# Phase-A tail hand-off: stores of the second-last block's h half and of the last x1 block, redistributed between the Activation and SP queues

A Trainium2 kernel in raw Bass, reviewed for correctness before it was run.

## The reference

~~~python
import numpy as np
import jax
import jax.numpy as jnp
def _softmax(x, axis=-1):
    return jax.nn.softmax(x, axis=axis)
def _gelu(x):
    return jax.nn.gelu(x, approximate=True)
def _silu(x):
    return jax.nn.silu(x)
def _sigmoid(x):
    return jax.nn.sigmoid(x)
def _layernorm(x, axis=-1, eps=1e-05):
    m = jnp.mean(x, axis=axis, keepdims=True)
    v = jnp.var(x, axis=axis, keepdims=True)
    return (x - m) / jnp.sqrt(v + eps)
def _scatter_add(tgt, idx, src, axis=0):
    return tgt.at[idx].add(src)
def _segment_sum(src, seg, n):
    return jax.ops.segment_sum(src, seg, n)
kernel_name = 'mk_adaln_ffn_d2_seqx_r4_659ede'
def setup_inputs(seed: int=0):
    np.random.seed(seed)
    _w = jnp.asarray
    def _rec_inputs():
        import jax
        import jax.numpy as jnp
        _rk = jax.random.key(seed)
        x = -7.109e-05 + 0.9999 * jax.random.normal(jax.random.fold_in(_rk, 1), (64, 64, 512), jnp.float32)
        _lenS = 64 - jax.random.randint(jax.random.fold_in(_rk, 7), (64,), 0, max(1, 64 // 4) + 1, jnp.int32)
        _lenS2 = 64 - jax.random.randint(jax.random.fold_in(_rk, 8), (64,), 0, max(1, 64 // 4) + 1, jnp.int32)
        itok_B_0_7 = jax.random.randint(jax.random.fold_in(_rk, 11), (64,), 0, 8, jnp.int32)
        itok_B_0_6 = jax.random.randint(jax.random.fold_in(_rk, 12), (64,), 0, 7, jnp.int32)
        return (x, itok_B_0_7, itok_B_0_6)
    x, itok_B_0_7, itok_B_0_6 = _rec_inputs()
    def _L0_cond_setup():
        import jax, jax.numpy as jnp
        import numpy as np
        B, C, D, T, N_SUBJECTS = (128, 64, 64, 512, 8)
        key = jax.random.key(seed)
        kx, ks, kw = jax.random.split(key, 3)
        x = jax.random.normal(kx, (B, C, T), dtype=jnp.float32)
        subjects = jax.random.randint(ks, (B,), 0, N_SUBJECTS, dtype=jnp.int64)
        weights = jax.random.normal(kw, (N_SUBJECTS, C, D), dtype=jnp.float32) * (1.0 / C ** 0.5)
        return {'x': x, 'subjects': subjects, 'weights': weights}
    _L0_cond_all = _L0_cond_setup()
    _L0_cond_in = {k: v for k, v in _L0_cond_all.items() if k in ('weights',)}
    del _L0_cond_all
    def _L0_ffn_setup():
        import jax, jax.numpy as jnp
        import numpy as np
        GROUP_SIZE = 64
        def ternary_quant(w_fp32, g=GROUP_SIZE):
            w = w_fp32.astype(jnp.bfloat16)
            w_g = w.reshape(-1, g)
            scale = jnp.clip(jnp.mean(jnp.abs(w_g), axis=-1, keepdims=True), 1e-08, None)
            q = jnp.clip(jnp.round(w_g / scale), -1, 1)
            w_hat = (q * scale).reshape(w.shape)
            return w + jax.lax.stop_gradient(w_hat - w)
        def rms_norm(x):
            eps = jnp.finfo(x.dtype).eps.astype(jnp.float32)
            xf = x.astype(jnp.float32)
            inv = jax.lax.rsqrt(jnp.mean(xf * xf, axis=-1, keepdims=True) + eps)
            return (xf * inv).astype(x.dtype)
        key = jax.random.key(seed)
        k1, k2, k3 = jax.random.split(key, 3)
        B, S, D = (2, 512, 512)
        H = 4 * D
        x = jax.random.normal(k1, (B, S, D), dtype=jnp.float32).astype(jnp.bfloat16)
        w_gate_up = jax.random.normal(k2, (2 * H, D), dtype=jnp.float32) * 0.02
        w_proj = jax.random.normal(k3, (D, H), dtype=jnp.float32) * 0.02
        return {'x': x, 'w_gate_up': w_gate_up, 'w_proj': w_proj}
    _L0_ffn_all = _L0_ffn_setup()
    _L0_ffn_in = {k: v for k, v in _L0_ffn_all.items() if k in ('w_gate_up', 'w_proj')}
    del _L0_ffn_all
    def _L1_cond_setup():
        import jax, jax.numpy as jnp
        import numpy as np
        B, T, D_IN, D_OUT = (16, 512, 512, 512)
        N_ADAPTERS, RANK = (8, 16)
        key = jax.random.key(seed)
        k_x, k_w, k_a, k_b, k_s, k_idx = jax.random.split(key, 6)
        x = jax.random.normal(k_x, (B, T, D_IN), dtype=jnp.float32)
        W = jax.random.normal(k_w, (D_OUT, D_IN), dtype=jnp.float32) * (1.0 / np.sqrt(D_IN))
        A = jax.random.normal(k_a, (N_ADAPTERS, RANK, D_IN), dtype=jnp.float32) * 0.02
        Bm = jax.random.normal(k_b, (N_ADAPTERS, D_OUT, RANK), dtype=jnp.float32) * 0.02
        scalings = jnp.ones((N_ADAPTERS,), dtype=jnp.float32)
        adapter_idx = jax.random.randint(k_idx, (B,), 0, N_ADAPTERS, dtype=jnp.int32)
        return {'x': x, 'W': W, 'A': A, 'Bm': Bm, 'scalings': scalings, 'adapter_idx': adapter_idx}
    _L1_cond_all = _L1_cond_setup()
    _L1_cond_in = {k: v for k, v in _L1_cond_all.items() if k in ('W', 'A', 'Bm', 'scalings')}
    del _L1_cond_all
    def _L1_ffn_setup():
        import jax, jax.numpy as jnp
        import numpy as np
        TOP_K = 2
        key = jax.random.key(seed)
        k1, k2, k3, k4, k5 = jax.random.split(key, 5)
        B, S, H, O, E = (2, 256, 512, 512, 8)
        hidden_states = jax.random.normal(k1, (B, S, H), dtype=jnp.float32)
        router_w = jax.random.normal(k2, (O * E, H), dtype=jnp.float32) * 0.02
        router_b = jnp.zeros((O * E,), dtype=jnp.float32)
        expert_w = jax.random.normal(k3, (E, O, H), dtype=jnp.float32) * 0.02
        expert_b = jnp.zeros((E, O), dtype=jnp.float32)
        return {'hidden_states': hidden_states, 'router_w': router_w, 'router_b': router_b, 'expert_w': expert_w, 'expert_b': expert_b}
    _L1_ffn_all = _L1_ffn_setup()
    _L1_ffn_in = {k: v for k, v in _L1_ffn_all.items() if k in ('router_w', 'router_b', 'expert_w', 'expert_b')}
    del _L1_ffn_all
    return {'x': x, 'itok_B_0_7': itok_B_0_7, 'itok_B_0_6': itok_B_0_6, 'L0_cond_weights': _L0_cond_in['weights'], 'L0_ffn_w_gate_up': _L0_ffn_in['w_gate_up'], 'L0_ffn_w_proj': _L0_ffn_in['w_proj'], 'L1_cond_W': _L1_cond_in['W'], 'L1_cond_A': _L1_cond_in['A'], 'L1_cond_Bm': _L1_cond_in['Bm'], 'L1_cond_scalings': _L1_cond_in['scalings'], 'L1_ffn_router_w': _L1_ffn_in['router_w'], 'L1_ffn_router_b': _L1_ffn_in['router_b'], 'L1_ffn_expert_w': _L1_ffn_in['expert_w'], 'L1_ffn_expert_b': _L1_ffn_in['expert_b']}
def reference(x, itok_B_0_7, itok_B_0_6, L0_cond_weights, L0_ffn_w_gate_up, L0_ffn_w_proj, L1_cond_W, L1_cond_A, L1_cond_Bm, L1_cond_scalings, L1_ffn_router_w, L1_ffn_router_b, L1_ffn_expert_w, L1_ffn_expert_b):
    import jax
    import jax.numpy as jnp
    def _L0_cond_ref(x, subjects, weights):
        import jax, jax.numpy as jnp
        import numpy as np
        B, C, D, T, N_SUBJECTS = (128, 64, 64, 512, 8)
        w = weights[subjects]
        out = jnp.einsum('bct,bcd->bdt', x, w)
        return out
    def _L0_ffn_ref(x, w_gate_up, w_proj):
        import jax, jax.numpy as jnp
        import numpy as np
        GROUP_SIZE = 64
        def ternary_quant(w_fp32, g=GROUP_SIZE):
            w = w_fp32.astype(jnp.bfloat16)
            w_g = w.reshape(-1, g)
            scale = jnp.clip(jnp.mean(jnp.abs(w_g), axis=-1, keepdims=True), 1e-08, None)
            q = jnp.clip(jnp.round(w_g / scale), -1, 1)
            w_hat = (q * scale).reshape(w.shape)
            return w + jax.lax.stop_gradient(w_hat - w)
        def rms_norm(x):
            eps = jnp.finfo(x.dtype).eps.astype(jnp.float32)
            xf = x.astype(jnp.float32)
            inv = jax.lax.rsqrt(jnp.mean(xf * xf, axis=-1, keepdims=True) + eps)
            return (xf * inv).astype(x.dtype)
        wq_gu = ternary_quant(w_gate_up)
        gu = jnp.einsum('bsd,hd->bsh', x, wq_gu)
        gate, up = jnp.split(gu, 2, axis=-1)
        h = jax.nn.silu(gate) * up
        hn = rms_norm(h)
        wq_p = ternary_quant(w_proj)
        return jnp.einsum('bsh,dh->bsd', hn, wq_p)
    def _L1_cond_ref(x, W, A, Bm, scalings, adapter_idx):
        import jax, jax.numpy as jnp
        import numpy as np
        B, T, D_IN, D_OUT = (16, 512, 512, 512)
        N_ADAPTERS, RANK = (8, 16)
        H = jnp.einsum('btd,od->bto', x, W)
        A_b = A[adapter_idx]
        B_b = Bm[adapter_idx]
        s_b = scalings[adapter_idx]
        xa = jnp.einsum('btd,brd->btr', x, A_b)
        delta = jnp.einsum('btr,bor->bto', xa, B_b)
        delta = jax.lax.stop_gradient(delta * s_b[:, None, None])
        return H + delta
    def _L1_ffn_ref(hidden_states, router_w, router_b, expert_w, expert_b):
        import jax, jax.numpy as jnp
        import numpy as np
        TOP_K = 2
        B, S, H = hidden_states.shape
        E, O, _ = expert_w.shape
        T = B * S
        h = hidden_states.reshape(T, H)
        logits = (h @ router_w.T + router_b).reshape(T, O, E)
        probs = jax.nn.softmax(logits.astype(jnp.float32), axis=-1)
        w, sel = jax.lax.top_k(probs, TOP_K)
        w = w / jnp.sum(w, axis=-1, keepdims=True)
        w = w.astype(h.dtype)
        t_idx = jnp.arange(T)[:, None, None]
        c = jnp.zeros((T, E), dtype=h.dtype).at[t_idx, sel].add(w)
        expert_out = jnp.einsum('th,eoh->teo', h, expert_w) + expert_b[None, :, :]
        final = jnp.einsum('te,teo->to', c, expert_out)
        return final.reshape(B, S, O)
    x = x + _L0_ffn_ref(_L0_cond_ref(x, itok_B_0_7, L0_cond_weights), L0_ffn_w_gate_up, L0_ffn_w_proj)
    x = x + _L1_ffn_ref(_L1_cond_ref(x, L1_cond_W, L1_cond_A, L1_cond_Bm, L1_cond_scalings, itok_B_0_6), L1_ffn_router_w, L1_ffn_router_b, L1_ffn_expert_w, L1_ffn_expert_b)
    return x
_drawn_inputs = setup_inputs
def setup_inputs(seed=0):
    import zlib
    import numpy as np
    out = dict(_drawn_inputs(seed))
    spreads = {'L1_cond_scalings': (1.0, 0.2),
     'L1_ffn_router_b': (0.0, 0.1),
     'L1_ffn_expert_b': (0.0, 0.1)}
    factors = {}
    for name, (base, spread) in spreads.items():
        noise = np.random.default_rng([zlib.crc32(name.encode()), seed]).standard_normal(out[name].shape)
        drawn = base * np.exp(spread * noise) if base else spread * noise
        out[name] = jnp.asarray(drawn.astype(out[name].dtype))
    for name, factor in factors.items():
        out[name] = (out[name] * factor).astype(out[name].dtype)
    return out
~~~

## The kernel before

This version passed the check below.

Parts that the change does not touch are left out, as marked.

~~~python
from contextlib import ExitStack
import concourse.bass as bass
from concourse import mybir
F32 = mybir.dt.float32
F32R = mybir.dt.float32r
BF16 = mybir.dt.bfloat16
I32 = mybir.dt.int32
U16 = mybir.dt.uint16
ALU = mybir.AluOpType
ACT = mybir.ActivationFunctionType
AX = mybir.AxisListType
P = 128
D = 512
DC = D // P
NB_SAMPLES = 64
C = 64
T = NB_SAMPLES * C
BLK = 512
SUB = BLK // P
NBLK = T // BLK
SPB = BLK // C
HID = 4 * D
HC = HID // P
GROUP = 64
E = 8
RANK = 16
NT = T // P
PT = 8
KT = 12
KD = 2
EPS = 1.1920928955078125e-07
SCALE_FLOOR = 1.0011717677116394e-08
UW = 2 * D
STEP = [128.0, 32.0, 8.0, 2.0]
UNITS = [u for j in range(HC) for u in ([("up", j), ("down", j // 2)] if j % 2 == 0 else [("up", j)])]
NU = len(UNITS)
def units_of(j):
    return [k for k, u in enumerate(UNITS) if u == ("up", j) or (j % 2 == 0 and u == ("down", j // 2))]
FRONT_AT = {1: ("t0",), 2: ("t1",), 3: ("xa",), 5: ("h0",), 7: ("h1",)}
RING = 6
AHEAD = 2
GU_ORDER = []
FIRST = ["q0", "q1", "mix0@0", "mix1@0", "q2"]
PAIRS = HC // 2
# ... lines 45 to 62 left out
SECOND = ["ss"] + [f"gu{_j}" for _j in range(HC - AHEAD, HC)] + ["t0", "t1", "xa", "h0", "h1"]
GU_ORDER += [(1, _j) for _j in range(HC - AHEAD, HC)]
REST = ["mix0", "mix1", "ss"]
# ... lines 66 to 68 left out
LAST = [name for name in REST if name != "h1"]
TAIL = ["ss", "last h1", "t0", "t1", "xa", "h0", "h1"]
KEPT = list(range(HC - RING, HC - 1))
SECOND_ORDER = KEPT + list(range(HC - RING)) + [HC - 1]
# ... lines 73 to 82 left out
def use(i, name):
    if isinstance(i, int):
# ... lines 85 to 88 left out
        elif i == 1:
            n = len(FIRST) + SECOND.index(name)
        elif i == NBLK or (i == NBLK - 1 and name == "h1"):
            n = len(FIRST) + len(SECOND) + (NBLK - 3) * len(REST) + len(LAST) + TAIL.index(name if i == NBLK else "last h1")
        elif i == NBLK - 1:
            n = len(FIRST) + len(SECOND) + (NBLK - 3) * len(REST) + LAST.index(name)
# ... lines 95 to 104 left out
def build(nc, x, idx7, idx6, cond_w, w_ffn, WcT, AT, Bt, scal, rwT, rb, ewT, eb, out):
    h_dram = nc.dram_tensor("h_scratch", (NT, P, DC, 2, P), F32, kind="Internal").ap()
    lead_dram = nc.dram_tensor("lead_scratch", (NT, P, D), F32, kind="Internal").ap()
    code_dram = nc.dram_tensor("code_scratch", (NT, P, 4 * D), BF16, kind="Internal").ap()
    hid_dram = nc.dram_tensor("hid_scratch", (HC - RING, P, BLK), F32, kind="Internal").ap()
    x1_dram = nc.dram_tensor("x1_scratch", (T, D), F32, kind="Internal").ap()
    root = ExitStack()
    with root:
        def sb(name, shape, dt, ctx=root):
            return ctx.enter_context(nc.sbuf_tensor(name, shape, dt))
        def pb(name, shape, ctx=root, dt=F32):
            return ctx.enter_context(nc.psum_tensor(name, shape, dt))
        def sem(name):
            return root.enter_context(nc.semaphore(name))
# ... lines 119 to 168 left out
        xa_lo = sb("xa_lo", [P, BLK], F32R, pa)
        ht = sb("ht", [P, 2, 2, BLK], F32R, pa)
        slot = [pb(f"slot{s}", [P, 2, BLK], pa) for s in range(2)]
        pj = [pb(f"pj{s}", [P, D], pa) for s in range(SUB)]
# ... lines 173 to 181 left out
        HO = D // 2
# ... lines 183 to 193 left out
        L = sb("L", [P, 2, E, HO], F32, p2)
# ... lines 195 to 238 left out
        filled = sem("filled")
        drained = sem("drained")
        act_half = sem("act_half")
        gate_ready = sem("gate_ready")
# ... lines 243 to 251 left out
        xa_hi_ready = sem("xa_hi_ready")
        h_stored = sem("h_stored")
        q_in = sem("q_in")
        q_step = sem("q_step")
# ... lines 256 to 281 left out
        eb_in = sem("eb_in")
        x1_in = [sem("x1_in0"), sem("x1_in1")]
        ex_filled = sem("ex_filled")
        w_ready = sem("w_ready")
        spill_in = [sem("spill_in0"), sem("spill_in1")]
        summed = sem("summed")
        bias_step = sem("bias_step")
        ex_seeded = sem("ex_seeded")
        exp_step = sem("exp_step")
        out_done = [sem("out_done0"), sem("out_done1")]
        block = root.enter_context(nc.Block())
        A_USES = len(FIRST) + len(SECOND) + (NBLK - 2) * len(REST) + len(TAIL)
        def l1_use(l, name):
            return use(l + 1, name)
        def act_halves(i, k):
            if isinstance(i, int) and i == 0:
                return k
            return 2 + (i - 1) * 6 + k
        def l1_halves(l, k):
            if isinstance(l, int) and l == NBLK - 1:
                return 2 + (NBLK - 1) * 6 + k
            return act_halves(l + 1, 2 + k)
        XB = x.rearrange("(i s p) t -> i p s t", s=SUB, p=P)
        X1B = x1_dram.rearrange("(i s p) t -> i p s t", s=SUB, p=P)
        HB = h_dram.rearrange("(i s) p c v k -> i c v p s k", s=SUB)
        HT = h_dram.rearrange("n p c v k -> n p (c v k)")
        OT = out.rearrange("(n p) d -> n p d", p=P)
        X1T = x1_dram.rearrange("(n p) d -> n p d", p=P)
        def split_slot(i, j):
            if isinstance(i, int) and i == 1:
                r = second_ring(j)
                hi, lo = (hid_hi, hid_lo) if r < 2 else (y_hi, y_lo)
                return hi[:, r % 2, :], lo[:, r % 2, :]
            return hid_hi[:, j % 2, :], hid_lo[:, j % 2, :]
        def one(ap, i):
            if isinstance(i, int):
                return ap[i]
            names = " ".join("abcdef"[:len(ap.shape) - 1])
            return ap[bass.ds(i, 1)].rearrange(f"z {names} -> (z a) {names[2:]}"
                                               .replace("(z a)", "(z a)"))
        @block.sync
        def _(sp):
            def gather_mix(i, w, done, samples=range(SPB)):
                for q in samples:
                    v = sp.value_load(subject_i[0:1, bass.ds(i * SPB + q, 1)], min_val=0, max_val=E - 1)
                    r = (q % 2) * C
                    sp.dma_start(w[r:r + C, q // 2, r:r + C],
                                 cond_w[bass.ds(v * C, C), :]).then_inc(done, 16)
            def load_h(n, u):
                sp.dma_start(hb[:, u, :, :, :].bitcast(F32).rearrange("p c v k -> p (c v k)"), one(HT, n)).then_inc(hb_in[u], 16)
            def keep_hid(j):
                sp.wait_ge(drained, use(1, f"gu{j}")[0] + 1)
                sp.dma_start(hid_dram[j], hid1[:, j % RING, :]).then_inc(hid1_out[j % RING], 16)
            def fetch_hid(r):
                p = len(KEPT) + r
                sp.wait_ge(hid1_out[r % RING], 16 * (r // RING + 1))
                sp.wait_ge(lo_ready, HC + r + 1)
                sp.wait_ge(sq_ready, HC + r + 1)
                sp.dma_start(hid1[:, second_slot(p), :], hid_dram[r]).then_inc(hid1_in[second_slot(p)], 16)
            sp.dma_start(subject_i[:, :], idx7).then_inc(subject_in, 16)
            sp.wait_ge(dconst, 2)
            sp.wait_ge(subject_in, 16)
            gather_mix(0, mixw, mixw_in, range(SPB // 2))
            def load_raw(k):
                sp.wait_ge(q_in, 2 * (k - 2))
                sp.dma_start(q_raw[:, k % 3, :], w_ffn[k]).then_inc(qraw_in[k % 3], 16)
            sp.dma_start(x_res[:, :, :], one(XB, 1)).then_inc(xmix1_in, 16)
            gather_mix(1, mixw1, mixw1_in, range(3))
            load_raw(3)
            load_raw(4)
            gather_mix(1, mixw1, mixw1_in, range(3, SPB))
            sp.dma_start(hid1[:, RING - 2, :].rearrange("p (c n) -> p c n", c=DC),
                         AT.rearrange("(c p) n -> p c n", p=P)).then_inc(raw_small, 16)
            sp.dma_start(hid1[:, RING - 1, :], Bt).then_inc(raw_small, 16)
            sp.dma_start(idx_i[:, :], idx6).then_inc(small_in, 16)
            sp.dma_start(scal_sb[:, :], scal).then_inc(small_in, 16)
            for k in range(5, NU):
                load_raw(k)
                if k == 9:
                    sp.wait_ge(drained, use(1, "mix1")[0] + 1)
                    sp.dma_start(x_mix[:, :, :], WcT.rearrange("(c p) n -> p c n", p=P)).then_inc(raw_small, 16)
                    sp.dma_start(x_res[:, :, :], one(XB, 0)).then_inc(xres_in, 16)
                for j in range(HC - RING):
                    if k == units_of(j + RING)[0]:
                        keep_hid(j)
            for r in range(5):
                fetch_hid(r)
            sp.wait_ge(w_lo_ready, 3)
            sp.dma_start(x_mix[:, :, :], one(XB, 2)).then_inc(xmix_in, 16)
            gather_mix(2, mixw, mixw_in)
            for r in range(5, HC - RING):
                fetch_hid(r)
            with sp.Fori(3, NBLK) as i:
                mixed = sp.snap(use(i - 1, "mix1")[0] + 1)
                sp.wait_ge(drained, mixed)
                sp.dma_start(x_mix[:, :, :], one(XB, i)).then_inc(xmix_in, 16)
                gather_mix(i, mixw, mixw_in)
            sp.wait_ge(drained, use(NBLK - 1, "mix1")[0] + 1)
            sp.dma_start(bias_sb[:, :, :, :], rb).then_inc(braw_in, 16)
            sp.wait_ge(drained, use(NBLK - 1, f"gu{HC - 1}")[0] + 1)
            for e in range(E):
                sp.dma_start(rraw[:, e, :, :].rearrange("p c o -> p (c o)"), rwT[e]).then_inc(rraw_in[e], 16)
                if e == 1:
                    sp.wait_ge(proj_done, NBLK * HC)
                    load_h(0, 0)
            load_h(1, 1)
            sp.wait_ge(h_stored, 128 * NBLK)
            def spill_lead(n, u):
                sp.dma_start(one(lead_dram, n), lead[:, u, :]).then_inc(lead_out[u], 16)
            def spill_half(n, s):
                sp.dma_start(one(code_dram, n)[:, s * (2 * D):(s + 1) * (2 * D)],
                             half_code[:, s, :, :].bitcast(BF16).rearrange("p q n -> p (q n)")).then_inc(half_out[s], 16)
            def load_lead(n, u):
                sp.dma_start(lead_in[:, u, :], one(lead_dram, n)).then_inc(spill_in[u], 16)
            def load_halves(n):
                sp.dma_start(half_in[:, :, :, :].bitcast(BF16).rearrange("p s q n -> p (s q n)"), one(code_dram, n)).then_inc(half_in_done, 16)
            def spill(n, u, first, both, second):
                sp.wait_ge(joined, first)
                spill_half(n, 0)
                sp.wait_ge(lead_ready, both)
                spill_lead(n, u)
                sp.wait_ge(joined, second)
                spill_half(n, 1)
            for u in range(2):
                sp.wait_ge(plane_filled, (u + 1) * PT)
                load_h(2 + u, u)
                spill(u, u, 2 * u + 1, 2 * u + 2, 2 * u + 2)
            for u in range(2):
                sp.wait_ge(lead_out[u], 16)
                load_lead(u, u)
            for s in range(2):
                sp.wait_ge(half_out[s], 32)
            load_halves(0)
            def tiles(m):
                left = [sp.snap(m * (2 * PT) + (u + 1) * PT) for u in range(2)]
                marks = [[sp.snap(m * 4 + (2 * u + k)) for k in (1, 2, 2)] for u in range(2)]
                for u in range(2):
                    sp.wait_ge(plane_filled, left[u])
                    load_h(m * 2 + (2 + u), u)
                    spill(m * 2 + u, u, *marks[u])
            with sp.Fori(1, NT // 2 - 3) as m:
                tiles(m)
            sp.wait_ge(decoded, 1)
            load_halves(1)
            with sp.Fori(NT // 2 - 3, NT // 2 - 1) as m:
                tiles(m)
            sp.wait_ge(plane_filled, (NT - 1) * PT)
            load_h(0, 0)
            for b in range(4):
                sp.wait_ge(plane_filled, (NT - 1) * PT + 4 + (b + 1))
                for e in (2 * b, 2 * b + 1):
                    sp.dma_start(eraw[:, e, :, :].rearrange("p c o -> p (c o)"), ewT[e]).then_inc(eraw_in[e], 16)
            load_h(1, 1)
            sp.wait_ge(seeded, NT * PT)
            sp.dma_start(eb_sb[:, :, :], eb).then_inc(eb_in, 16)
            spill(NT - 2, 0, 2 * NT - 3, 2 * NT - 2, 2 * NT - 2)
            load_lead(2, 0)
            sp.wait_ge(decoded, 2)
            load_halves(2)
            sp.wait_ge(lead_ready, 2 * NT)
            sp.dma_start(xin[:, 0, :], X1T[0]).then_inc(x1_in[0], 16)
            sp.dma_start(xin[:, 1, :], X1T[1]).then_inc(x1_in[1], 16)
            spill(NT - 1, 1, 2 * NT - 1, 2 * NT, 2 * NT)
            def ahead(n, u, wait):
                sp.wait_ge(exp_step, wait)
                sp.dma_start(xin[:, u, :], one(X1T, n + 2)).then_inc(x1_in[u], 16)
            def ahead_choices(n, u, wait, ready):
                sp.wait_ge(decoded, ready)
                load_halves(n + 3)
                sp.wait_ge(summed, wait)
                load_lead(n + 3, 1 - u)
            for u in range(2):
                ahead(u, u, u * E + 1)
                ahead_choices(u, u, (u + 2) * E, u + 3)
            with sp.Fori(1, NT // 2 - 2) as m:
                waits = [[sp.snap(m * (2 * E) + (u * E + k)) for k in (1, 2 * E)] for u in range(2)]
                ready = [sp.snap(m * 2 + (u + 3)) for u in range(2)]
                for u in range(2):
                    ahead(m * 2 + u, u, waits[u][0])
                    ahead_choices(m * 2 + u, u, waits[u][1], ready[u])
            for u in range(2):
                sp.wait_ge(lead_out[u], 16 * (NT // 2))
                sp.wait_ge(half_out[u], 16 * NT)
            for n in range(NT - 4, NT - 2):
                ahead(n, n % 2, n * E + 1)
                if n + 3 < NT:
                    ahead_choices(n, n % 2, (n + 2) * E, n + 3)
            for u in range(2):
                sp.wait_ge(out_done[u], 16 * (NT // 2))
        @block.gpsimd
        def _(pool):
            pool.wait_ge(dconst, 1)
            pool.wait_ge(subject_in, 16)
            for q in range(SPB // 2, SPB):
                v = pool.value_load(subject_i[0:1, q:q + 1], min_val=0, max_val=E - 1)
                r = (q % 2) * C
                pool.dma_start(mixw[r:r + C, q // 2, r:r + C], cond_w[bass.ds(v * C, C), :]).then_inc(mixw0_in, 16)
            nc.gpsimd.iota(adapter_i[:, :], pattern=[[0, 1]], base=0, channel_multiplier=1).then_inc(consts, 1)
            nc.gpsimd.memset(ident[:, :], 0.0).then_inc(ident_ready, 1)
            pool.wait_ge(ident_ready, 1)
            nc.gpsimd.affine_select(out=ident[:, :], in_=ident[:, :], compare_op=ALU.not_equal, fill=1.0,
                                    base=0, pattern=[[-1, P]], channel_multiplier=1).then_inc(ident_ready, 1)
            nc.gpsimd.memset(minus_half[:, :], -0.5).then_inc(ident_ready, 1)
            pool.wait_ge(ident_ready, 3)
            def power(i):
                pool.wait_ge(drained, use(i + 1, "ss")[0] + 1)
                if not (isinstance(i, int) and i == 0):
                    pool.wait_ge(x1_ready, i * SUB)
                nc.gpsimd.tensor_tensor(inv[:, :], var[:, :], minus_half[:, :], ALU.pow).then_inc(inv_ready, 1)
            power(0)
            with pool.Fori(1, NBLK - 1) as i:
# ... lines 493 to 495 left out
        def _(act):
# ... lines 497 to 531 left out
            def silu(i, j):
                n, s = use(i, f"gu{j}")
                act.wait_ge(filled, n + 1)
                if isinstance(i, int) and i < 2:
                    k = gu_count(i, j)
                    if k >= 2:
                        act.wait_ge(drained, use(GU_ORDER[k - 2][0], f"gu{GU_ORDER[k - 2][1]}")[0] + 1)
                else:
                    k = j
                    act.wait_ge(drained, (use(i, f"gu{j - 2}")[0] if j >= 2 else use(i, "mix0")[0]) + 1)
                nc.scalar.activation(gate[:, k % 2, :], slot[s % 2][:, 0, :], ACT.Silu).then_inc(gate_ready, 1)
            def high(i, j, h):
# ... lines 544 to 561 left out
            def hidden(i, j, square=True):
                act.wait_ge(drained, use(i, f"gu{j}")[0] + 1)
                high(i, j, hid[:, j % 2, :])
                if square:
                    hid_square(i, j, hid[:, j % 2, :])
            def second_hidden(p):
                j = SECOND_ORDER[p]
                if j in KEPT or j == HC - 1:
                    act.wait_ge(drained, use(1, f"gu{j}")[0] + 1)
                else:
                    act.wait_ge(hid1_in[second_slot(p)], 16 * (j // len(KEPT) + 1))
                high_and_square(1, p, hid1[:, second_slot(p), :])
            def turn(l, u):
                n, s = l1_use(l, f"t{u}")
                act.wait_ge(filled, n + 1)
                nc.scalar.activation(x1t_hi[:, 2 * u:2 * u + 2, :], slot[s % 2][:, :, :], ACT.Copy).then_inc(act_half, 1)
# ... lines 578 to 580 left out
            def adapt(l):
                act.wait_ge(xa_masked, l + 1)
                nc.scalar.activation(xa_hi[:, :], xa[:, :], ACT.Copy).then_inc(xa_hi_ready, 1)
            def copy_h(l, u):
                n, s = l1_use(l, f"h{u}")
                act.wait_ge(filled, n + 1)
                if u == 1:
                    act.wait_ge(h_stored, l * 128 + 64)
                nc.scalar.activation(ht[:, :, 0, :], slot[s % 2][:, :, :], ACT.Copy).then_inc(act_half, 1)
            def send_h(l, u):
                n, s = l1_use(l, f"h{u}")
                act.wait_ge(drained, n + 1)
                for b in range(2):
                    for v in range(2):
                        dst = HB[l, 2 * u + b, v] if isinstance(l, int) else \
                            HB[bass.ds(l, 1), 2 * u + b, v].rearrange("z p s k -> (z p) s k")
                        act.dma_start(dst, ht[:, b, v, :].bitcast(F32).rearrange("p (s k) -> p s k", k=P))\
                            .then_inc(h_stored, 16)
            def store_h(l, u):
                copy_h(l, u)
                send_h(l, u)
            def store_x1(i):
                act.wait_ge(x1_ready, (i + 1) * SUB)
                act.dma_start(one(X1B, i), x_res[:, :, :]).then_inc(x1_stored, 16)
            act.dma_start(q_raw[:, 0, :], w_ffn[0]).then_inc(qraw_in[0], 16)
            act.dma_start(x_mix[:, :, :], one(XB, 0)).then_inc(xmix_in, 16)
            for k in range(1, 3):
                act.dma_start(q_raw[:, k, :], w_ffn[k]).then_inc(qraw_in[k], 16)
            act.wait_ge(dconst, 3)
            nc.scalar.activation(sq[:, 0:1], ones_col[:, :], ACT.Silu).then_inc(table_in, 1)
            quant_in(0)
            quant_in(1)
            quant_out(0)
            mix(0)
            quant_in(2)
            quant_in(3)
            for h in range(PAIRS):
                j = 2 * h
                more = h < PAIRS - 1
                if more:
                    quant_in(3 * h + 4)
                silu(0, j)
                quant_out(3 * h + 1)
                if h:
                    silu(1, j - 2)
                quant_out(3 * h + 2)
                act.wait_ge(drained, use(0, f"gu{j}")[0] + 1)
                square(0, j, hid[:, j % 2, :])
                if more:
                    quant_mean(3 * h + 4)
                    quant_in(3 * h + 5)
                silu(0, j + 1)
                high(0, j, hid[:, j % 2, :])
                if more:
                    quant_out(3 * h + 3)
                act.wait_ge(drained, use(0, f"gu{j + 1}")[0] + 1)
                square(0, j + 1, hid[:, (j + 1) % 2, :])
                high(0, j + 1, hid[:, (j + 1) % 2, :])
                if h:
                    silu(1, j - 1)
                else:
                    mix(1)
                if h < PAIRS - 2:
                    quant_in(3 * h + 6)
                if h == 0:
                    small_weights()
            second_hidden(0)
            silu(1, HC - 2)
            for p in range(1, 4):
                second_hidden(p)
            silu(1, HC - 1)
            store_x1(0)
            linear_weights()
            for p in range(4, HC):
                second_hidden(p)
                if p in (5, 6):
                    turn(0, p - 5)
                if p == 8:
                    adapt(0)
                if p == 10:
                    store_h(0, 0)
                if p == 13:
                    store_h(0, 1)
            act.wait_ge(h_stored, 128)
            def block(i):
                mix(i)
                for j in range(HC):
                    silu(i, j)
                    if j == 0:
                        store_x1(i - 1)
                    hidden(i, j)
                    if j in (1, 2):
                        turn(i - 1, j - 1)
                    if j == 3:
                        adapt(i - 1)
                    if j == 5:
                        store_h(i - 1, 0)
                    if j == 7 and not isinstance(i, int):
                        store_h(i - 1, 1)
            with act.Fori(2, NBLK - 1) as i:
                block(i)
                act.wait_ge(h_stored, i * 128)
            block(NBLK - 1)
            def split_router(e):
                act.wait_ge(rraw_in[e], 16)
                nc.scalar.activation(rw_hi[:, e, :, :], rraw[:, e, :, :], ACT.Copy).then_inc(rhi, 1)
            def seed(s, b):
                nc.scalar.activation(plane[b][:, :, :], bias_sb[:, s, 2 * b:2 * b + 2, :], ACT.Copy).then_inc(seeded, 1)
            act.wait_ge(proj_done, NBLK * HC)
            split_router(0)
            split_router(1)
            store_h(NBLK - 2, 1)
            store_x1(NBLK - 1)
            act.wait_ge(braw_in, 16)
            seed(0, 0)
            turn(NBLK - 1, 0)
            turn(NBLK - 1, 1)
            split_router(2)
            split_router(3)
            adapt(NBLK - 1)
            for b in range(1, 4):
                seed(0, b)
            split_router(4)
            split_router(5)
            act.wait_ge(h_stored, 128 * (NBLK - 1))
            copy_h(NBLK - 1, 0)
            send_h(NBLK - 1, 0)
            split_router(6)
            split_router(7)
            copy_h(NBLK - 1, 1)
            send_h(NBLK - 1, 1)
            def evacuate(n, s, planes=range(4)):
                for b in planes:
                    act.wait_ge(plane_filled, n * PT + (4 * s + b + 1))
                    nc.scalar.activation(L[:, s, 2 * b:2 * b + 2, :], plane[b][:, :, :], ACT.Copy).then_inc(evac, 1)
                    if not (isinstance(n, int) and n == NT - 1 and s == 1):
                        act.wait_ge(evac, n * PT + (4 * s + b + 1))
                        seed(1 - s, b)
            def stand(n, s):
                act.wait_ge(tour, n * (2 * KT) + (s + 1) * KT)
                if not isinstance(n, int) or n * 2 + s > 1:
                    act.wait_ge(joined, n * 2 + (s - 1))
                flat = L[:, s, :, :].rearrange("p e n -> p (e n)")
                nc.scalar.activation(sgn[:, s, :], flat, ACT.Sign).then_inc(signs, 1)
                act.wait_ge(signs, n * 2 + (s + 1))
                for q in range(4):
                    at = slice(2 * q * HO, (2 * q + 2) * HO)
                    nc.scalar.activation(sgn[:, s, at].bitcast(U16), sgn[:, s, at], ACT.Relu,
                                         scale=255.0 * STEP[q], bias=step_col[:, q:q + 1]).then_inc(placed, 1)
            def router(n, u):
                evacuate(n, 0)
                if not (isinstance(n, int) and n == 0):
                    stand(n - 1, 1)
                evacuate(n, 1)
                stand(n, 0)
            def weigh(n, u, trip):
                act.wait_ge(spill_in[u], trip * 16 + 16)
                if not (isinstance(n, int) and n < 2):
                    act.wait_ge(summed, n * E - E)
                nc.scalar.activation(wts[:, u, 0, :], lead_in[:, u, :], ACT.Sigmoid).then_inc(w_ready, 1)
                nc.scalar.activation(wts[:, u, 1, :], lead_in[:, u, :], ACT.Sigmoid, scale=-1.0).then_inc(w_ready, 1)
            act.wait_ge(b_const, 4)
            act.wait_ge(x1_stored, 16 * NBLK)
            evacuate(0, 0)
            act.wait_ge(h_stored, 16 * 4 * 2 * NBLK)
            evacuate(0, 1)
            stand(0, 0)
            router(1, 1)
            router(2, 0)
            with act.Fori(1, NT // 2 - 5) as m:
                router(m * 2 + 1, 1)
                router(m * 2 + 2, 0)
            weigh(0, 0, 0)
            weigh(1, 1, 0)
            for n in range(NT - 9, NT - 1):
                router(n, n % 2)
            def split_expert(e):
                act.wait_ge(eraw_in[e], 16)
                nc.scalar.activation(ew_hi[:, e, :, :], eraw[:, e, :, :], ACT.Copy).then_inc(ehi, 1)
            evacuate(NT - 1, 0)
            stand(NT - 2, 1)
            evacuate(NT - 1, 1, (0, 1))
            split_expert(0)
            evacuate(NT - 1, 1, (2,))
            split_expert(1)
            evacuate(NT - 1, 1, (3,))
            for e in range(2, E):
                split_expert(e)
            stand(NT - 1, 0)
            stand(NT - 1, 1)
            def store(n, u):
                if isinstance(n, int) and n == 0:
                    act.wait_ge(bias_step, E)
                act.wait_ge(exp_step, n * E + E)
                act.dma_start(one(OT, n), res[:, u, :]).then_inc(out_done[u], 16)
            def load_h(n, u):
                act.dma_start(hb[:, u, :, :, :].bitcast(F32).rearrange("p c v k -> p (c v k)"), one(HT, n)).then_inc(hb_in[u], 16)
            def seed_expert(n, e):
                act.wait_ge(exp_step, n * E + (e + 1))
                nc.scalar.activation(ex[e][:, :], eb_sb[:, e, :], ACT.Copy).then_inc(ex_seeded, 1)
            act.wait_ge(eb_in, 16)
            def pair(m):
                for u in range(2):
                    if not (isinstance(m, int) and u == 0):
                        weigh(m * 2 + (u + 2), u, m + 1)
                    for e in range(E):
                        seed_expert(m * 2 + u, e)
                    if isinstance(m, int) and u == 0:
                        weigh(2, 0, 1)
                    store(m * 2 + u, u)
                    load_h(m * 2 + (u + 2), u)
            pair(0)
            with act.Fori(1, NT // 2 - 1) as m:
                pair(m)
            for e in range(E):
                seed_expert(NT - 2, e)
            store(NT - 2, 0)
            store(NT - 1, 1)
        @block.vector
        def _(dve):
            nc.vector.memset(mixw[:, :, :], 0.0).then_inc(dconst, 1)
            nc.vector.memset(mixw1[:, :, :], 0.0).then_inc(dconst, 1)
            nc.vector.memset(ones_col[:, :], 1.0).then_inc(dconst, 1)
# ... lines 804 to 825 left out
            def mix(i):
                hi, lo = (y1_hi, y1_lo) if isinstance(i, int) and i == 1 else (y_hi, y_lo)
                for u in range(2):
                    n, s = use(i, f"mix{u}")
                    dve.wait_ge(act_half, act_halves(i, u) + 1)
                    nc.vector.tensor_tensor(lo[:, 2 * u:2 * u + 2, :], slot[s % 2][:, :, :],
                                            hi[:, 2 * u:2 * u + 2, :].bitcast(F32), ALU.subtract).then_inc(drained, 1)
            def quant_scale(k):
                n, s = use(0, f"q{k}")
                dve.wait_ge(filled, n + 1)
                nc.vector.tensor_scalar(q_scale[:, :], slot[s % 2][:, :, :].rearrange("p a n -> p (a n)"),
                                        SCALE_FLOOR, None, ALU.max).then_inc(drained, 1)
            def quant_floor(k):
                dve.wait_ge(mean_ready, (k - 1) // 3)
                nc.vector.tensor_scalar(q_scale[:, :], q_scale[:, :], SCALE_FLOOR, None, ALU.max).then_inc(drained, 1)
            def quant_gap(k):
                n, s = use(0, f"q{k}")
                mag, res_k = q_mag[:, k % 3, :], q_res[:, k % 2, :]
                dve.wait_ge(drained, n + 1)
                nc.vector.tensor_tensor(q_gap[:, :], q_scale[:, :], mag, ALU.subtract).then_inc(q_step, 1)
                if k >= 2:
# ... lines 847 to 862 left out
            def product(i, j):
# ... lines 864 to 868 left out
                g = gu_count(i, j) % 2 if isinstance(i, int) else j % 2
                nc.vector.tensor_tensor(hid[:, j % 2, :], gate[:, g, :], slot[s % 2][:, 1, :], ALU.mult).then_inc(drained, 1)
            def second_product(j):
                n, s = use(1, f"gu{j}")
# ... lines 873 to 877 left out
                nc.vector.tensor_tensor(hid1[:, j % RING, :], gate[:, gu_count(1, j) % 2, :], slot[s % 2][:, 1, :],
                                        ALU.mult).then_inc(drained, 1)
            def low(i, j, h):
                dve.wait_ge(hi_ready, i * HC + (j + 1))
# ... lines 882 to 907 left out
            def finish(i):
# ... lines 909 to 911 left out
                if not (isinstance(i, int) and i == 0):
                    dve.wait_ge(inv_ready, i)
                nc.vector.tensor_scalar(var[:, :], slot[s % 2][:, 0, 0:SUB], 1.0 / HID, EPS, ALU.mult, ALU.add).then_inc(drained, 1)
                dve.wait_ge(inv_ready, i + 1)
                dve.wait_ge(xres_in, 16 * (i + 1))
# ... lines 917 to 919 left out
            def turn(l, u):
                n, s = l1_use(l, f"t{u}")
                dve.wait_ge(act_half, l1_halves(l, u) + 1)
                nc.vector.tensor_tensor(x1t_lo[:, 2 * u:2 * u + 2, :], slot[s % 2][:, :, :],
                                        x1t_hi[:, 2 * u:2 * u + 2, :].bitcast(F32), ALU.subtract).then_inc(drained, 1)
            def adapt(l):
                n, s = l1_use(l, "xa")
                dve.wait_ge(filled, n + 1)
                if isinstance(l, int):
# ... lines 929 to 934 left out
                dve.wait_ge(xa_hi_ready, l + 1)
                nc.vector.tensor_tensor(xa_lo[:, :], xa[:, :], xa_hi[:, :].bitcast(F32), ALU.subtract).then_inc(drained, 1)
            def split_h(l, u):
                n, s = l1_use(l, f"h{u}")
                dve.wait_ge(act_half, l1_halves(l, 2 + u) + 1)
                nc.vector.tensor_tensor(ht[:, :, 1, :], slot[s % 2][:, :, :], ht[:, :, 0, :].bitcast(F32),
                                        ALU.subtract).then_inc(drained, 1)
            quant(0)
            quant(1)
# ... lines 944 to 1028 left out
            FIELD = 0x7F800000
            FOLD = 0x7B80
# ... lines 1031 to 1172 left out
        def _(pe):
            mm = nc.tensor.matmul
            def take(n):
                if not (isinstance(n, int) and n < 2):
                    pe.wait_ge(drained, n - 1)
            def mix(i):
                second = isinstance(i, int) and i == 1
# ... lines 1180 to 1204 left out
            def gu(i, j):
                n, s = use(i, f"gu{j}")
                take(n)
                if j == 0:
                    pe.wait_ge(drained, use(i, "mix1")[0] + 1)
                if first_block(i):
                    pe.wait_ge(w_done, UNITS.index(("up", j)) + 1)
# ... lines 1212 to 1238 left out
            def turn(l, u):
                pe.wait_ge(x1_ready, (l + 1) * SUB)
                n, s = l1_use(l, f"t{u}")
                take(n)
                for b in range(2):
# ... lines 1244 to 1248 left out
            def adapt(l):
                n, s = l1_use(l, "xa")
                take(n)
                pe.wait_ge(drained, l1_use(l, "t1")[0] + 1)
                prods = [(w, y, c) for c in range(DC) for w, y in ((a_hi, x1t_hi), (a_hi, x1t_lo), (a_lo, x1t_hi))]
                for q, (w, y, c) in enumerate(prods):
                    last = mm(slot[s % 2][:, 0, :], w[:, c, :], y[:, c, :], start=(q == 0), stop=(q == len(prods) - 1))
                last.then_inc(filled, 1)
            def linear(l, u):
                n, s = l1_use(l, f"h{u}")
                take(n)
                for b in range(2):
# ... lines 1261 to 1266 left out
                    if u == 0 and b == 0:
                        pe.wait_ge(drained, l1_use(l, "xa")[0] + 1)
                    mm(slot[s % 2][:, b, :], b_hi[:, o], xa_hi[:, :], start=False, stop=False)
                    mm(slot[s % 2][:, b, :], b_hi[:, o], xa_lo[:, :], start=False, stop=False)
# ... lines 1271 to 1399 left out
def kernel(**inputs):
# ... lines 1401 to 1423 left out
    for name, a in laid_out.items():
        a = np.ascontiguousarray(a)
        arrays[f"in_{name}"] = a
        args.append(nc.dram_tensor(f"in_{name}", a.shape, mybir.dt.from_np(a.dtype), kind="ExternalInput").ap())
    args.append(nc.dram_tensor("out_0", (T, D), F32, kind="ExternalOutput").ap())
# ... lines 1429 to 1432 left out
~~~

## The change

The change takes work off the Activation engine at the seam between the block loop and the router phase. The four h stores of the second-last block's upper half are issued by SP, between its router-weight loads, once DVE has written the low part of `ht`. The store of the last x1 block moves behind the two transposed-x1 copies, whose data already depends on x1. ACT can then go straight from `copy_h` to seeding the first router plane and the turns without stopping for DVE.

~~~diff
--- before.py
+++ after.py
@@ -383,8 +383,14 @@
                 sp.dma_start(rraw[:, e, :, :].rearrange("p c o -> p (c o)"), rwT[e]).then_inc(rraw_in[e], 16)
                 if e == 1:
                     sp.wait_ge(proj_done, NBLK * HC)
                     load_h(0, 0)
+                if e == 2:
+                    sp.wait_ge(drained, l1_use(NBLK - 2, "h1")[0] + 1)
+                    for b in range(2):
+                        for v in range(2):
+                            sp.dma_start(HB[NBLK - 2, 2 + b, v], ht[:, b, v, :].bitcast(F32).rearrange("p (s k) -> p s k", k=P))\
+                                .then_inc(h_stored, 16)
             load_h(1, 1)
             sp.wait_ge(h_stored, 128 * NBLK)
             def spill_lead(n, u):
                 sp.dma_start(one(lead_dram, n), lead[:, u, :]).then_inc(lead_out[u], 16)
@@ -688,14 +694,14 @@
                 nc.scalar.activation(plane[b][:, :, :], bias_sb[:, s, 2 * b:2 * b + 2, :], ACT.Copy).then_inc(seeded, 1)
             act.wait_ge(proj_done, NBLK * HC)
             split_router(0)
             split_router(1)
-            store_h(NBLK - 2, 1)
-            store_x1(NBLK - 1)
+            copy_h(NBLK - 2, 1)
             act.wait_ge(braw_in, 16)
             seed(0, 0)
             turn(NBLK - 1, 0)
             turn(NBLK - 1, 1)
+            store_x1(NBLK - 1)
             split_router(2)
             split_router(3)
             adapt(NBLK - 1)
             for b in range(1, 4):
~~~

## The check

The check is the build for the chip, then a run in the instruction-level simulator with its race detector on. The run must end, and the outputs must be finite and agree with the reference within bounds. The ways it can end:

A. it passes
B. a data race: two accesses to the same memory (SBUF, PSUM or DRAM) that nothing orders, a PSUM bank conflict among them
C. a semaphore race: a wait that different increments can meet, or an increment or clear that is not ordered with a wait and can change what the wait sees
D. deadlock or hang: instructions wait on each other for ever, whether the build finds the cycle, the simulator stops, or the run times out
E. NaN or inf turns up in an output or on the way
F. wrong values: finite, but they differ from the reference by more than the check allows
G. a read of memory that was never written or still holds another tile's data, or an access out of bounds
H. the build refuses the kernel: no space, an operand or instruction that the hardware rules do not allow, or a check of the builder such as low-precision accumulation
I. the chip stops the program with an error

## The review, before the run

With these constants NBLK = 8, HC = 16 and SUB = 4. The change moves four DMAs and one store. It also moves two ACT waits that the moved calls contained, so what those waits protected is checked too.

**h_stored counts.** Each half adds 4 × 16 = 64. `copy_h(6, 1)` waits for 6·128 + 64 = 832. SP's four stores bring the count to 896, which is what `act.wait_ge(h_stored, 128 * (NBLK - 1))` needs. ACT issues no other h store in between. The final total is 1024, matching SP's `128 * NBLK` and ACT's `16 * 4 * 2 * NBLK`. SP's increments follow `drained` for h1, which follows `act_half` from that same copy, so they cannot satisfy the 832 wait early. Safe.

**ht.** SP reads it after `sp.wait_ge(drained, l1_use(NBLK - 2, "h1")[0] + 1)`. That covers DVE's low half and, through `act_half`, ACT's high half. The next writer, `copy_h(NBLK-1, 0)`, waits for 896. Safe.

**DRAM.** `HB[NBLK - 2, 2 + b, v]` is the same destination that `send_h` used. `load_h(0,0)` and `load_h(1,1)` read other tiles. Safe.

**Deadlock.** SP stops after issuing rraw 0, 1 and 2. The awaited drain needs ACT's `split_router(0)` and `split_router(1)`, then `copy_h`. `split_router(3)` and later come after that drain. The old ACT already waited for the same drain before `split_router(2)`, so DVE cannot need rraw 3 first. No cycle.

**x_res.** `store_x1` still waits on x1_ready 32. Later reuse is gated by `act.wait_ge(x1_stored, 16 * NBLK)`. Safe.

**act_half order.** h1 of block 6, then t0, then t1: unchanged.

**PSUM under `seed(0, 0)`: the least trusted place.** `slot` takes 2 × 2 banks and `pj` takes 4 × 1, so phase A fills all eight banks. `plane[b]` is `[P, 2, HO]`, which is 512 fp32 or one bank. `seed(0, 0)` precedes `turn(NBLK - 1, 0)` and both later h halves. Those overwrite both banks of both slots, so `plane[0]` cannot lie in a slot. It must lie on a `pj` bank.

DVE reads the `pj` banks in `finish(NBLK-1)`. It first writes `var` and increments `drained` for ss. It then waits for `inv_ready` from GpSimd and only afterwards forms x1, counted by `x1_ready`. Those lines are partly hidden, but x1 = x + projection · inv has no other source.

Before the change, ACT reached `seed(0, 0)` after two waits that covered this:
- `act.wait_ge(drained, n + 1)` in `send_h(NBLK-2, 1)`, since DVE drains h1 after ss;
- `act.wait_ge(x1_ready, (i + 1) * SUB)`, i.e. 32, in `store_x1(NBLK-1)`.

Both are now gone from in front of the seed. What remains, beside the two `rraw_in` waits of `split_router`, which count weight loads:
- `proj_done` 128 says only that PE has finished writing `pj`.
- `filled` for the last h1: in TAIL, ss is use t and last h1 is use t+1. PE's `take(t+1)` waits `drained >= t`, which covers uses 0..t−1 and not ss. PE asks for x1_ready 32 only in `turn(NBLK-1, ·)`, which comes later.
- `h_stored` 832 covers earlier stores only.
- `braw_in` depends on mix1 of the last block.

None of these follows DVE's `pj` reads. `seed` has no wait of its own. ACT's write to `plane[0]` is therefore unordered with DVE's read of the same bank. In likely timing the h1 matmuls and `copy_h` cover the finish, so values may come out right, but no semaphore says so. The PSUM page also makes a simultaneous ACT write and DVE read of one bank and quadrant a collision. The later seeds 1 to 3 are safe, because `turn(NBLK-1, ·)` waits on `filled`, which depends on x1_ready.

Numerics, shapes and dtypes are unchanged.

A 9%, B 83%, C 2%, D 2%, E 0.5%, F 2%, G 1%, H 0.3%, I 0.2%

Forecast: B

## The result

The version failed with a data race.

~~~text
PsumBankConflict: PSUM bank conflict (core 0): Activation WRITE(plane0) and the earlier DVE READ(pj0) both use PSUM bank 4, partitions 0-31, and nothing orders them: the earlier instruction is DVE instruction #635 and engine Activation is only synchronized with DVE instructions through #633. Two engines may not access one 2048-byte PSUM bank within the same 32-partition quadrant at the same time, reads included and whether or not their bytes overlap (here partitions 0-127 on DVE and 0-127 on Activation): the bank is one single-ported RAM per partition and the hardware does not arbitrate. On trn2 the NEFF runs to completion and NRT reports TRAINIUM_NC_ERROR_TYPE_PSUM_COLLISION (NRT_EXEC_COMPLETED_WITH_ERR, code 1004), a colliding read can return corrupted data and a colliding Activation or DVE write is mostly dropped; measured for every pairing of a PE write, an Activation read or write and a DVE read or write in one block, clean across quadrants and across banks. Order the two with a semaphore wait, or put them on different banks. (neuron-cc's scheduler fences such pairs, in a pass concourse does not run; Tile serializes the accesses to each PSUM bank.)
Prior Instruction I-4145 : DVE TensorScalarPtr wait:S[xres_in]>=128 out=[dt.float32@x_res_set:[[2048, 128], [1, 512]]] in=[dt.float32@pj0_set:[[512, 128], [1, 512]], dt.float32@inv_set:[[4, 128], [1, 1]], dt.float32@x_res_set:[[2048, 128], [1, 512]]] op0=AluOpType.mult reverse0=False op1=AluOpType.add reverse1=False apply_transpose=False is_tensor_scalar_addr=False is_scalar_tensor_tensor=True is_tensor_tensor_scan=False negate_second_output=False  update:S[x1_ready]++1
Current Instruction I-2017 : ACT Activation wait:S[braw_in]>=16 out=[dt.float32@plane0_set:[[512, 128], [1, 512]]] in=[dt.float32@bias_sb_set:[[4096, 128], [1, 512]], 0, 1, 0] func=ActivationFunctionType.Copy  update:S[seeded]++1
~~~

## The repair

A later version passed the same check. Against the failing version:

~~~diff
--- before.py
+++ after.py
@@ -690,18 +690,19 @@
             def split_router(e):
                 act.wait_ge(rraw_in[e], 16)
                 nc.scalar.activation(rw_hi[:, e, :, :], rraw[:, e, :, :], ACT.Copy).then_inc(rhi, 1)
             def seed(s, b):
                 nc.scalar.activation(plane[b][:, :, :], bias_sb[:, s, 2 * b:2 * b + 2, :], ACT.Copy).then_inc(seeded, 1)
             act.wait_ge(proj_done, NBLK * HC)
             split_router(0)
             split_router(1)
             copy_h(NBLK - 2, 1)
+            act.wait_ge(x1_ready, NBLK * SUB)
             act.wait_ge(braw_in, 16)
             seed(0, 0)
             turn(NBLK - 1, 0)
             turn(NBLK - 1, 1)
             store_x1(NBLK - 1)
             split_router(2)
             split_router(3)
             adapt(NBLK - 1)
             for b in range(1, 4):
~~~

## Why

The fault is the order of ACT's instructions at the end of the block loop. After the change ACT runs `split_router(0)`, `split_router(1)`, `copy_h(NBLK - 2, 1)`, `act.wait_ge(braw_in, 16)` and then `seed(0, 0)`. `seed` holds no wait of its own. It writes `plane[0]`, which the tool places on the same PSUM bank as `pj0`, bank 4.

Nothing orders the seed after the last read of `pj0`. The earlier instruction in the message is DVE's TensorScalarPtr. It reads `pj0`, `inv` and `x_res`, writes `x_res`, waits for `xres_in` at 128 and increments `x1_ready`. `finish(i)` waits for `16 * (i + 1)` on `xres_in`, so 128 means i = 7, the last block. This instruction forms part of the last x1 block from the last projection.

The waits ACT has passed before the seed do not cover that read.
- `proj_done` at `NBLK * HC` = 128 counts the projections, which fill `pj`. It does not count the reads of `pj`.
- `copy_h` waits for `filled` of the last h1. In `TAIL`, "ss" is use t and "last h1" is use t+1. PE's `take(t+1)` waits for `drained` ≥ t, that is, for uses 0 to t−1. The ss drain is use t, and `finish` reads `pj0` after that drain, so neither is covered.
- `h_stored` at 832 counts earlier stores, and `braw_in` follows `mix1` of the last block.

This agrees with the message: the read is DVE #635, and ACT is synchronized with DVE only through #633.

The version before the change had `store_x1(NBLK - 1)` in front of the seed. Inside it, `act.wait_ge(x1_ready, (i + 1) * SUB)` waits for 8 · 4 = 32. That wait guarded the DMA's source and, as a side effect, also ordered the seed behind all `pj` reads of the last block. Moving the call behind the turns took the side effect away. The drain wait inside the old `send_h` left this place too. Whether it would have covered the reads on its own depends on where DVE places the h1 split, in lines not shown.

The one added line of the repair, `act.wait_ge(x1_ready, NBLK * SUB)`, stands before `seed(0, 0)` and waits for 32. The semaphore is incremented by the reading instruction itself, as `update:S[x1_ready]++1` shows. At 32 the four reads of every block are complete. This is a real ordering, not a way to quiet the checker, and the repaired version passed.

The repair keeps everything else: the four stores issued by SP, their wait on `drained`, and the late position of `store_x1(NBLK - 1)`. It gives back the order that the moved store had carried. Seeds 1 to 3 needed no repair: they follow ACT's turns, whose `filled` waits on PE instructions that come after `pe.wait_ge(x1_ready, (l + 1) * SUB)`. Moving `seed(0, 0)` behind the turns should give the same order (not run).

The message does not say which DVE instructions #633 and #634 are. Nor does it show how close in time the read and the write came, or whether any output value was wrong.

## On a chip

Yes, it can do harm. The Trainium skill's PSUM page says that a ScalarE write and a VectorE read on one bank and quadrant at the same time raise a collision error (status 1004), with mostly wrong data read; a write that collided only with a read landed intact in its measurements. If ACT arrived earlier still, the code shows the seed would replace the projection in `pj0` before x1 is formed; nothing shown tells whether chip timing would bring the two together.

## The review in hindsight

The review was right in letter, instruction and cause. The deciding step was to ask what the moved calls had been waiting for, and then to list what still stood before `seed(0, 0)`. Two calculations closed it. The bank count put `plane[0]` on a `pj` bank, because the slots are overwritten by the later turns. The `TAIL` count showed that PE's `take(t+1)` stops one short of the ss drain. It also rightly cleared seeds 1 to 3 and the SP stores, all of which the repair leaves alone.

One of its reasons rests on lines not shown. It counted `act.wait_ge(drained, n + 1)` in the old `send_h` as cover, "since DVE drains h1 after ss". Being after the ss drain is not by itself being after the `pj` reads: `finish` increments `drained` for ss before it reads `pj`. That wait covers the read of `pj0` if DVE splits h1 after it, and the order is in lines left out. The `x1_ready` wait in `store_x1` was enough by itself, so the conclusion stands.

## What to carry to other kernels

When a call is moved past others, list the waits inside it and ask what each one ordered for the instructions that followed, not only for the call's own operands. Where PSUM banks are reused between phases, the first write under the new name must be ordered after every access under the old one, reads included. A semaphore that says the producer filled the bank says nothing about its readers. Work out exactly how many uses a `take`-style wait covers, since the use just before the current one may still be open.
